# A change to a kernel

A Trainium2 kernel in raw Bass. Each change is traced through the code before it is run; then its result is given, and at the end why.

## The inputs

The reference program's inputs, by name, type and shape:

~~~text
x: float32 [3125, 256]
src: int32 [50000]
dst: int32 [50000]
edge_weight1: float32 [50000, 1]
L0_gnn_mW1: float32 [513, 256]
L0_gnn_mb1: float32 [256]
L0_gnn_ln_g: float32 [256]
L0_gnn_ln_b: float32 [256]
L0_gnn_mW2: float32 [256, 256]
L0_gnn_mb2: float32 [256]
L0_gnn_uW1: float32 [512, 256]
L0_gnn_ub1: float32 [256]
L0_gnn_uW2: float32 [256, 256]
L0_gnn_ub2: float32 [256]
L0_mix_Wqkv: float32 [1536, 256]
L0_mix_Wout: float32 [256, 512]
L0_mix_bout: float32 [256]
L0_ffn_gamma: float32 [256]
L0_ffn_beta: float32 [256]
L0_ffn_Wr: float32 [256, 8]
L0_ffn_br: float32 [8]
L0_ffn_W1: float32 [8, 256, 512]
L0_ffn_b1: float32 [8, 512]
L0_ffn_W2: float32 [8, 512, 256]
L0_ffn_b2: float32 [8, 256]
~~~

## The kernel

This version passes the check below. Parts that the changes do not touch are left out, as marked.

~~~python
import concourse.bass as bass
from concourse import mybir
from contextlib import ExitStack
F32 = mybir.dt.float32
F32R = mybir.dt.float32r
F16 = mybir.dt.float16
I32 = mybir.dt.int32
U32 = mybir.dt.uint32
U16 = mybir.dt.uint16
ALU = mybir.AluOpType
ACT = mybir.ActivationFunctionType
AX = mybir.AxisListType
EPS = 1e-5
ROUND = 12582912.0
RSQRT_MAGIC = 1597463007
class Steps:
    def __init__(self, engine, semaphore):
        self.engine, self.semaphore, self.count, self.turns = engine, semaphore, 0, None
    def did(self, instruction):
        instruction.then_inc(self.semaphore, 1)
        self.count += 1
    def join(self):
        self.engine.wait_ge(self.semaphore, self.count if self.turns is None else self.turns + self.count)
    def enter(self, index, first, per_turn):
        self.turns, self.start, self.per_turn = (index - first) * per_turn, self.count, per_turn
    def leave(self, trips):
        assert self.count - self.start == self.per_turn, (self.count, self.start)
        self.turns, self.count = None, self.start + self.per_turn * trips
def gps_layer(nc, x, src, dst, edge_weight1, mW1, mb1, ln_g, ln_b, mW2, mb2, uW1, ub1, uW2, ub2,
              Wqkv, Wout, bout, gamma, beta, Wr, br, W1, b1, W2, b2, out):
    N, D = x.shape
    E = src.shape[0]
    NP = 125
    NB = N // NP
    EC = E // NP
    KD = D // 128
    G = 2
    UE = 128 * G
    TURN = 10
    UNITS = -(-((E + NB * (UE - 1)) // UE) // TURN) * TURN
    TILES = UNITS * G
    HD = 64
    NQ = Wqkv.shape[0] // 3
    HEADS = NQ // HD
    QC = NQ // 128
    NE, _, HID = W1.shape
    HC = HID // 128
    TOPK = 2
    SLOT_TILES = (TOPK * N + NE * 127) // 128
    KT = TOPK * NB
    HR = NP + 2
    assert NP * NB == N and NP * EC == E and SLOT_TILES % 2 == 0 and D == 256
    dst_table = nc.dram_tensor("dst_table", [N, D], F32).ap()
    sorted_edges = nc.dram_tensor("sorted_edges", [128 * TILES, 4], F32).ap()
    expert_in = nc.dram_tensor("expert_in", [SLOT_TILES * 128, D], F32).ap()
    expert_out = nc.dram_tensor("expert_out", [SLOT_TILES * 128, D], F32).ap()
    ctx = ExitStack()
    with ctx:
        def sem(name):
            return ctx.enter_context(nc.semaphore(name))
        base = (nc.sbuf_base + 31) // 32 * 32
        place, size_of, filled, cursor = {}, {}, {}, [base]
        def region(name, size):
            place[name], size_of[name], filled[name] = cursor[0], size, 0
            cursor[0] += (size + 31) // 32 * 32
        def at(name, shape, dt, owner, byte=0):
            return nc.alloc_sbuf_tensor_at(name, shape, dt, offset=place[owner] + byte)
        def nbytes(shape, dt):
            n = {F16: 2, U16: 2}.get(dt, 4)
            for k in shape[1:]:
                n *= k
            return (n + 31) // 32 * 32
        def inside(name, shape, dt, owner):
            t = at(name, shape, dt, owner, filled[owner])
            filled[owner] += nbytes(shape, dt)
            assert filled[owner] <= size_of[owner], (owner, name, filled[owner])
            return t
        NODE = NB * D * 4
# ... lines 79 to 88 left out
        ctx.enter_context(nc.sbuf_tensor("arena", [128, (cursor[0] - base) // 4], F32))
# ... lines 90 to 95 left out
        recs = at("recs_t", [128, TILES, 4], F32, "edges")
# ... lines 97 to 108 left out
        d2_f = at("d2_f_t", [128, EC], F32, "blocks", 18432)
        unit_le = at("unit_le_t", [1, UNITS, NB], F16, "work")
        defaults = at("defaults_t", [128, TILES // 10, 4], F32, "blocks", 20480)
        bias_bc = at("bias_bc_t", [128, D], F32, "work", 32768)
        bout_bc = at("bout_bc_t", [128, D], F32, "work", 33792)
        unit_f = at("unit_f_t", [1, UNITS], F32, "work", 16384)
        wkv_nat = at("wkv_nat_t", [128, 2 * QC, D], F32, "work", 20480)
        wout_nat = at("wout_nat_t", [128, KD, NQ], F32, "work", 28672)
        dst_stage = [at(f"dst_stage{i}", [128, D], F32, "work", 1024 * i) for i in range(2)]
        kv_sq = at("kv_sq_t", [128, 2 * NQ], F32, "work", 2048)
        k_n = [at(f"k_n{i}", [128, NQ], F32, "work", 6144 + 2048 * i) for i in range(2)]
        v_n = [at(f"v_n{i}", [128, NQ], F32, "work", 10240 + 2048 * i) for i in range(2)]
        zero_rows = at("zero_rows_t", [128, 2048], F32, "src_lo")
        msg1 = at("msg1_t", [128, TURN, G, D], F32, "work")
        hotT = at("hotT_t", [128, 2, UE], F32R, "work", 20480)
        msg1n = at("msg1n_t", [128, 2, G, D], F32, "work", 22528)
        msg1T = at("msg1T_t", [128, 2, KD, UE], F32, "work", 26624)
        msg2 = at("msg2_t", [128, 2, G, D], F32, "work", 30720)
        aggT = [at(f"aggT{i}", [128, KD, 4, NP], F32, "work", 4096 * i) for i in range(2)]
        hidT = [at(f"hidT{i}", [128, KD, 4, NP], F32, "work", 8192 + 4096 * i) for i in range(2)]
        xm = at("xm_t", [128, NB, D], F32, "work")
        xmT = [at(f"xmT{i}", [128, KD, NP], F32, "work", NODE + 1024 * i) for i in range(2)]
        w1_sb = at("w1_sb_t", [128, NE, KD, HID], F32, "src_hi")
        b1_bc = at("b1_bc_t", [128, NE, HID], F32, "src_hi", 32768)
        w2_sb = at("w2_sb_t", [128, NE, HC, D], F32, "blocks")
        b2_bc = at("b2_bc_t", [128, NE, D], F32, "blocks", 32768)
        slot_x = [at(f"slot_x{i}", [128, D], F32, "work", 1024 * i) for i in range(4)]
        slot_xT = [at(f"slot_xT{i}", [128, KD, 128], F32, "work", 4096 + 1024 * i) for i in range(2)]
        slot_h = [at(f"slot_h{i}", [128, HID], F32, "work", 6144 + 2048 * i) for i in range(2)]
        slot_hT = [at(f"slot_hT{i}", [128, HC, 128], F32, "work", 10240 + 2048 * i) for i in range(2)]
        slot_y = [at(f"slot_y{i}", [128, D], F32, "work", 14336 + 1024 * i) for i in range(2)]
        pick = [at(f"pick{i}", [128, TOPK, D], F32, "work", 16384 + 2048 * i) for i in range(4)]
        w = lambda n, s, t=F32: inside(n, s, t, "weights")
        mw1_sb = w("mw1_sb", [128, KD, 2, D])
        w2c_raw = w("w2c_raw", [128, KD, D])
        w2c = w("w2c", [128, KD, D])
        hot = at("hot_t", [128, TURN, G, 128], F32, "weights", filled["weights"])
        wkvT = w("wkvT", [128, KD, 2 * NQ])
        wq_nat = w("wq_nat", [128, QC, D])
        woutT = w("woutT", [128, QC, D])
        mixP = w("mixP", [128, QC, D])
        uw1_sb = at("uw1_sb", [128, 2 * KD, D], F32, "weights", filled["weights"] - 4 * QC * D)
        mixP_byte = filled["weights"] - 4 * QC * D
        b2tmp = at("b2tmp", [1, D], F32, "weights", mixP_byte)
        b2lo = at("b2lo", [1, D], F32, "weights", mixP_byte + 1024)
        b2pair = at("b2pair", [2, D], F32, "work", 17408)
        mb2_row = at("mb2_row", [1, D], F32, "weights", mixP_byte + 2048)
        ones2f = at("ones2f", [2, 128], F32, "weights", mixP_byte + 3072)
        pos_i = at("pos_i_t", [128, EC], I32, "weights", filled["weights"])
        mixG = w("mixG", [128, KD, D])
        uw2_sb = w("uw2_sb", [128, KD, D])
        place["late"], size_of["late"], filled["late"] = place["weights"], 4096, 0
        s = lambda n, sh, t=F32: inside(n, sh, t, "small")
        ident = s("ident", [128, 128])
        iota = s("iota", [128, 256])
        earlier = s("earlier", [128, 128])
        ones = s("ones", [128, 128])
        bw = s("bw", [2, D])
        bw_sel = s("bw_sel", [2, 128])
        b2row = s("b2row", [2, D], F32R)
        ones2 = s("ones2", [2, 128], F32R)
        g_col = s("g_col", [128, KD])
        b_col = s("b_col", [128, KD])
# ... lines 172 to 186 left out
        unit_blk = s("unit_blk", [1, UNITS], I32)
# ... lines 188 to 226 left out
        ps = ctx.enter_context(nc.psum_tensor("ps", [128, 8, 512], F32))
        def bank(b, n=512, rows=128, first=0):
            return ps[0:rows, b, first:first + n]
        edges_in, x_in, mw1_in, bw_in = sem("edges_in"), sem("x_in"), sem("mw1_in"), sem("bw_in")
        wmix_in, small_in, upd_w_in, uw1_in = sem("wmix_in"), sem("small_in"), sem("upd_w_in"), sem("uw1_in")
        defaults_out, zeros_out, recs_in, b2row_in = sem("defaults_out"), sem("zeros_out"), sem("recs_in"), sem("b2row_in")
        consts, fills, ident_ok = sem("consts"), sem("fills"), sem("ident_ok")
        dve_step, act_step, pool_step = sem("dve_step"), sem("act_step"), sem("pool_step")
        wT_ps, wT_sb = sem("wT_ps"), sem("wT_sb")
        b2_ps, b2_hl, b2row_ok, ones2_ok, w2c_ok = sem("b2_ps"), sem("b2_hl"), sem("b2row_ok"), sem("ones2_ok"), sem("w2c_ok")
        rowcnt_ok, counts_ps, pos_ok, units_ok = sem("rowcnt_ok"), sem("counts_ps"), sem("pos_ok"), sem("units_ok")
        scattered = [sem(f"scattered{h}") for h in range(2)]
        var_ok, sd_ok, xn_ok, xnT_ps, xnT_sb = sem("var_ok"), sem("sd_ok"), sem("xn_ok"), sem("xnT_ps"), sem("xnT_sb")
        pads_ok, tab_ps, tab_sb, dst_sb = sem("pads_ok"), sem("tab_ps"), sem("tab_sb"), sem("dst_sb")
        dst_out = [sem(f"dst_out{i}") for i in range(2)]
        kv_ps, sq_sb, v_sb, ss_ok, kvsd_ok, kn_ok, dots_ps = (sem(n) for n in (
            "kv_ps", "sq_sb", "v_sb", "ss_ok", "kvsd_ok", "kn_ok", "dots_ps"))
        wkv_centered, diag_ok, mixP_ps, mixP_sb, mixG_ps, mixG_sb = (sem(n) for n in (
            "wkv_centered", "diag_ok", "mixP_ps", "mixP_sb", "mixG_ps", "mixG_sb"))
        row_in = [sem(f"row_in{k}") for k in range(TURN)]
        hot_ready, hotT_ps, hotT_sb, pre_ps, pre_sb, msg1_sb, msg1n_sb = (sem(n) for n in (
            "hot_ready", "hotT_ps", "hotT_sb", "pre_ps", "pre_sb", "msg1_sb", "msg1n_sb"))
        rstd_ok, newton_step = sem("rstd_ok"), sem("newton_step")
        msg1T_ps, msg1T_sb, msg2_ps, msg2_sb, sum_ps, sum_sb = (sem(n) for n in (
            "msg1T_ps", "msg1T_sb", "msg2_ps", "msg2_sb", "sum_ps", "sum_sb"))
        aggT_ps, aggT_sb, hid_ps, hid_sb, upd_ps, x2_ok = (sem(n) for n in (
            "aggT_ps", "aggT_sb", "hid_ps", "hid_sb", "upd_ps", "x2_ok"))
        var1_ok, sd1_ok, var2_ok, sd2_ok, xm_ok, xmT_ps, xmT_sb, logit_ps = (sem(n) for n in (
            "var1_ok", "sd1_ok", "var2_ok", "sd2_ok", "xm_ok", "xmT_ps", "xmT_sb", "logit_ps"))
        gap_ok, exp_ok, hotk_ok, route_ps, slots_ok, tile_ok, sent = (sem(n) for n in (
            "gap_ok", "exp_ok", "hotk_ok", "route_ps", "slots_ok", "tile_ok", "sent"))
        w1_in, w2_in = sem("w1_in"), sem("w2_in")
        slot_in = [sem(f"slot_in{k}") for k in range(4)]
        slot_out = [sem(f"slot_out{k}") for k in range(2)]
        sxT_ps, sxT_sb, sh_ps, sh_pre, sh_sb, shT_ps, shT_sb, sy_ps, sy_sb = (sem(n) for n in (
            "sxT_ps", "sxT_sb", "sh_ps", "sh_pre", "sh_sb", "shT_ps", "shT_sb", "sy_ps", "sy_sb"))
        pick_in = [sem(f"pick_in{k}") for k in range(4)]
        picked, final_ok, stored = sem("picked"), sem("final_ok"), sem("stored")
        N_CONST, N_FILL = 5, 2
        N_DST = [(NB + 1) // 2, NB // 2]
        SMALL = 9
        CH = [list(range(t, min(t + 4, NB))) for t in range(0, NB, 4)]
        LAST = UNITS + 8
        def here(m, count):
            return not isinstance(m, int) or 0 <= m < count
        def steps(engine, body, first, last, trips_lo, trips_hi, turn):
            for n in range(first, turn * trips_lo):
                body(n, n % turn)
            with engine.Fori(trips_lo, trips_hi) as i:
                for k in range(turn):
                    body(turn * i + k, k)
            for n in range(turn * trips_hi, last):
                body(n, n % turn)
        def after(engine, semaphore, count):
            if not isinstance(count, int) or count > 0:
                engine.wait_ge(semaphore, count)
        def registers(engine, table, first, count, largest):
            _, values = nc.values_load_multi_w_load_instructions(
                table[0:1, bass.ds(first, count)], engines=[engine], min_val=0, max_val=largest)
            return values
        def load_blocks(engine, blk, first, k):
            if k in (0, 4, 8) and here(first, UNITS):
                count = min(4, TURN - k)
                blk.update(zip(range(k, k + count), registers(engine, unit_blk, first, count, NB - 1)))
        def load_experts(engine, ex, n, k):
            if k == 0:
                for name, first in (("wide", n), ("late", n - 2)):
                    if isinstance(n, int):
                        low, high = max(first, 0), min(first + 4, SLOT_TILES)
                    else:
                        low, high = first, first + 4
                    if isinstance(n, int) and high <= low:
                        continue
                    count = high - low if isinstance(n, int) else 4
                    skip = low - first if isinstance(n, int) else 0
                    for j, v in enumerate(registers(engine, tile_e, low, count, NE - 1)):
                        ex[name, skip + j] = v
        block = ctx.enter_context(nc.Block())
        @block.sync
        def _(sp):
# ... lines 307 to 330 left out
            sp.dma_start(sorted_edges.rearrange("(p a b) f -> p a (b f)", p=128, a=reps),
                         defaults[:].rearrange("p b f -> p (b f)").unsqueeze(1)
                         .broadcast_to([128, reps, TILES // 10 * 4])).then_inc(defaults_out, 16)
            reps = SLOT_TILES * D // 2048
            sp.dma_start(expert_in.rearrange("(p s) d -> p (s d)", p=128).rearrange("p (a b) -> p a b", a=reps),
                         zero_rows[:].unsqueeze(1).broadcast_to([128, reps, 2048])).then_inc(zeros_out, 16)
            sp.wait_ge(b2_hl, 1)
            sp.dma_start(b2pair[1:2, :], b2lo[:]).then_inc(b2row_in, 16)
# ... lines 339 to 344 left out
            for h in range(2):
                sp.wait_ge(scattered[h], 16 * EC // 2)
            sp.dma_start(recs[:], sorted_edges.rearrange("(p t) f -> p t f", p=128)).then_inc(recs_in, 16)
            sp.wait_ge(pre_ps, UNITS)
            for e in range(NE):
# ... lines 350 to 358 left out
            def slots_step(n, k):
                after(sp, sxT_ps, n - 3)
                sp.dma_start(slot_x[k][:], expert_in[bass.ts(n, 128), :]).then_inc(slot_in[k], 16)
            steps(sp, slots_step, 0, SLOT_TILES, 1, SLOT_TILES // 4, 4)
            for g in range(5):
# ... lines 364 to 368 left out
        def _(pool):
# ... lines 370 to 391 left out
            def carry_wait(k):
                st.did(pool.tensor_tensor(fence[:, k:k + 1], eps_col[0:1, :], eps_col[0:1, :], ALU.add))
            def scatter_group(i):
                for h in range(2):
                    after(pool, scattered[h], i * 128)
                    st.did(pool.tensor_copy(scat_idx[0:NP, h, :], pos_i[0:NP, bass.ds(16 * i + 8 * h, 8)]))
                    st.did(pool.tensor_copy(scat_rec[0:NP, h], rec_sb[0:NP, bass.ds(16 * i + 8 * h, 8), :]))
                    st.join()
                    carry_wait(h)
                    for c in range(8):
                        pool.indirect_dma_start(
                            out=sorted_edges, out_offset=bass.IndirectOffsetOnAxis(scat_idx[0:NP, h, c:c + 1], 0),
                            in_=scat_rec[0:NP, h, c, :], in_offset=None).then_inc(scattered[h], 16)
# ... lines 405 to 413 left out
            HALF = TURN // 2
# ... lines 415 to 443 left out
            def slots_step(n, k):
                pool.wait_ge(sy_sb, n + 1)
                pool.dma_start(expert_out[bass.ts(n, 128), :], slot_y[k % 2][:]).then_inc(slot_out[k % 2], 16)
            steps(pool, slots_step, 0, SLOT_TILES, 1, SLOT_TILES // 4, 4)
            for i in range(2):
# ... lines 449 to 458 left out
        def _(pe):
            def turn(out_, in_, rows):
                return pe.transpose(out_, in_, ident[0:rows, 0:rows])
            pe.wait_ge(consts, N_CONST)
# ... lines 463 to 476 left out
            pe.matmul(bank(6, NB), earlier[0:NP, :], rowcnt[0:NP, :], start=True, stop=True)
            pe.matmul(bank(6, NB, first=32), ones[0:NP, :], rowcnt[0:NP, :], start=True, stop=True).then_inc(counts_ps, 1)
            pe.wait_ge(mw1_in, 32)
            pe.wait_ge(bw_in, 32)
            pe.wait_ge(wT_sb, KD + 1)
            pe.wait_ge(pads_ok, 1)
            def turn_xn(t):
                pe.wait_ge(xn_ok, t + 1)
                if t >= 2:
                    pe.wait_ge(xnT_sb, t - 1)
                for k in range(KD):
                    m = turn(bank(t % 2, NP, first=k * NP), xn[0:NP, t, k * 128:k * 128 + 128], NP)
                m.then_inc(xnT_ps, 1)
# ... lines 490 to 509 left out
            def dots(t):
                pe.wait_ge(kn_ok, t + 1)
                pe.wait_ge(v_sb, t + 1)
                for j in range(QC):
                    m = pe.matmul(bank(6, 128, first=128 * j), v_n[t % 2][0:NP, j * 128:j * 128 + 128],
                                  k_n[t % 2][0:NP, j * 128:j * 128 + 128], start=(t == 0 and j == 0), stop=(t == NB - 1),
                                  skip_group_check=True)
                m.then_inc(dots_ps, 1)
            for t in range(NB):
# ... lines 519 to 526 left out
                for h in range(2):
                    for k in range(KD):
                        m = pe.matmul(bank(b + h, NQ, rows=NP), xnT[:, t, k, 0:NP], wkvT[:, k, h * NQ:h * NQ + NQ],
                                      start=(k == 0), stop=(k == KD - 1))
                m.then_inc(kv_ps, 1)
# ... lines 532 to 535 left out
            for j in range(QC):
                m = pe.matmul(bank(j // 2, D, first=j % 2 * D), k_n[0][:, j * 128:j * 128 + 128], woutT[:, j, :],
                              start=True, stop=True)
            m.then_inc(mixP_ps, 1)
            pe.wait_ge(mixP_sb, 1)
            for c in range(KD):
                for j in range(QC):
                    m = pe.matmul(bank(2 + c, D), wq_nat[:, j, c * 128:c * 128 + 128], mixP[:, j, :],
                                  start=(j == 0), stop=(j == QC - 1))
                m.then_inc(mixG_ps, 1)
            pe.wait_ge(b2row_ok, 1)
            pe.wait_ge(ones2_ok, 1)
            pe.wait_ge(w2c_ok, 1)
            pe.wait_ge(mixG_sb, KD)
            pe.wait_ge(units_ok, 1)
            blk = {}
            def edge_step(n, k):
                load_blocks(mybir.EngineType.PE, blk, n, k)
                if here(n, UNITS):
                    after(pe, hotT_sb, n + 1)
                    after(pe, pre_sb, n - 1)
                    for j in range(G):
                        for first, table in ((True, src_hi), (False, src_lo)):
                            m = pe.matmul(bank(1 + k % 2, D, first=j * D), hotT[0:HR, k % 2, j * 128:j * 128 + 128],
                                          table[0:HR, bass.ts(blk[k], 1), :].rearrange("p a n -> p (a n)"),
                                          start=first, stop=not first)
                    m.then_inc(pre_ps, 1)
                m_ = n - 6
                if here(m_, UNITS):
                    pe.wait_ge(msg1n_sb, m_ + 1)
                    after(pe, msg1T_sb, m_ - 1)
                    for c in range(KD):
                        for j in range(G):
                            m = turn(bank(3 + k % 2, 128, first=c * UE + j * 128),
                                     msg1n[:, k % 2, j, c * 128:c * 128 + 128], 128)
                    m.then_inc(msg1T_ps, 1)
                m_ = n + 1
                if here(m_, UNITS):
                    pe.wait_ge(hot_ready, 2 * m_ + 2)
                    after(pe, hotT_sb, m_)
                    for j in range(G):
                        m = turn(bank(0, 128, rows=HR, first=j * 128), hot[:, (k + 1) % TURN, j, 0:HR], 128)
                    m.then_inc(hotT_ps, 1)
                m_ = n - 7
                if here(m_, UNITS):
                    pe.wait_ge(msg2_sb, m_ + 1)
                    after(pe, sum_sb, m_)
                    for j in range(G):
                        m = pe.matmul(bank(7, D, rows=NP), hot[:, (k - 7) % TURN, j, 0:NP], msg2[:, (k + 1) % 2, j, :],
                                      start=(j == 0), stop=(j == G - 1))
                    m.then_inc(sum_ps, 1)
                m_ = n - 6
                if here(m_, UNITS):
                    pe.wait_ge(msg1T_sb, m_ + 1)
                    after(pe, msg2_sb, m_ - 1)
                    for j in range(G):
                        o = bank(5 + k % 2, D, first=j * D)
                        pe.matmul(o, ones2[:], b2row[:], start=True, stop=False)
                        for c in range(KD):
                            m = pe.matmul(o, msg1T[:, k % 2, c, j * 128:j * 128 + 128], w2c[:, c, :],
                                          start=False, stop=(c == KD - 1))
                    m.then_inc(msg2_ps, 1)
            steps(pe, edge_step, -2, LAST, 1, UNITS // TURN - 1, TURN)
            pe.wait_ge(uw1_in, 16)
            pe.wait_ge(upd_w_in, 48)
            pe.wait_ge(sum_sb, UNITS)
            done = 0
            for c, blocks in enumerate(CH):
                nb = len(blocks)
                t0 = blocks[0]
                if c >= 1:
                    pe.wait_ge(aggT_sb, c)
                for k in range(KD):
                    for i, t in enumerate(blocks):
                        m = turn(bank(k, NP, first=i * NP), agg[0:NP, t, k * 128:k * 128 + 128], NP)
                m.then_inc(aggT_ps, 1)
                pe.wait_ge(aggT_sb, c + 1)
                if c >= 1:
                    pe.wait_ge(hid_sb, c)
                for f in range(KD):
                    o = bank(2 + f, nb * NP)
                    for k in range(KD):
                        pe.matmul(o, uw1_sb[:, k, f * 128:f * 128 + 128], xnT[:, t0:t0 + nb, k, 0:NP],
                                  start=(k == 0), stop=False)
                    for k in range(KD):
                        m = pe.matmul(o, uw1_sb[:, KD + k, f * 128:f * 128 + 128], aggT[c % 2][:, k, 0:nb, :],
# ... lines 622 to 634 left out
            def turn_xm(t):
                pe.wait_ge(xm_ok, t + 1)
                if t >= 2:
                    pe.wait_ge(xmT_sb, t - 1)
                for k in range(KD):
                    m = turn(bank(t % 2, NP, first=k * NP), xm[0:NP, t, k * 128:k * 128 + 128], NP)
                m.then_inc(xmT_ps, 1)
# ... lines 642 to 652 left out
            pe.matmul(bank(3, NE * KT, rows=NP), earlier[0:NP, 0:NP], flat, start=True, stop=True)
            pe.matmul(bank(4, NE * KT, rows=NP), ones[0:NP, 0:NP], flat, start=True, stop=True).then_inc(route_ps, 1)
            pe.wait_ge(w1_in, 16 * (NE + 1))
            pe.wait_ge(w2_in, 16 * (NE + 1))
# ... lines 657 to 659 left out
            def slots_step(n, k):
# ... lines 661 to 671 left out
                if here(m_, SLOT_TILES):
                    pe.wait_ge(slot_in[(k + 1) % 4], 16 * ((m_ - (k + 1) % 4) // 4) + 16 if isinstance(m_, int)
                               else (m_ - (k + 1) % 4) * 4 + 16)
                    after(pe, sxT_sb, m_)
# ... lines 676 to 696 left out
        def stage_dst(act, t):
            act.wait_ge(tab_ps, t + 1)
            if t >= 2:
                act.wait_ge(dst_out[t % 2], 16 * (t // 2))
            act.activation(dst_stage[t % 2][0:NP, :], bank(4 + t % 2, D, rows=NP), ACT.Copy).then_inc(dst_sb, 1)
        @block.scalar
        def _(act):
            A = act.activation
            act.wait_ge(wT_ps, 1)
            A(wkvT[:, 0, :], ps[:, 4:6, :].rearrange("p a n -> p (a n)"), ACT.Copy).then_inc(wT_sb, 1)
            act.wait_ge(wT_ps, 2)
            A(wkvT[:, 1, :], ps[:, 2:4, :].rearrange("p a n -> p (a n)"), ACT.Copy).then_inc(wT_sb, 1)
            act.wait_ge(wT_ps, 3)
            A(woutT[:].rearrange("p j n -> p (j n)"), ps[:, 0:2, :].rearrange("p a n -> p (a n)"), ACT.Copy)\
# ... lines 711 to 721 left out
            for t in range(NB):
# ... lines 723 to 727 left out
                if t >= 2:
                    act.wait_ge(dots_ps, t - 1)
                A(v_n[t % 2][0:NP, :], ps[0:NP, b + 1, :], ACT.Copy).then_inc(v_sb, 1)
                act.wait_ge(ss_ok, t + 1)
                A(kv_ss[0:NP, :], kv_ss[0:NP, :], ACT.Sqrt, bias=eps_col[0:NP, :], scale=1.0 / HD).then_inc(kvsd_ok, 1)
            act.wait_ge(mixP_ps, 1)
            act.wait_ge(b2row_in, 16)
            act.wait_ge(ones2_ok, 1)
            A(mixP[:].rearrange("p j n -> p (j n)"), ps[:, 0:2, :].rearrange("p a n -> p (a n)"), ACT.Copy)\
                .then_inc(mixP_sb, 1)
            for h in range(2):
                act.wait_ge(scattered[h], 16 * EC // 2)
            for c in range(KD):
                act.wait_ge(mixG_ps, c + 1)
                A(mixG[:, c, :], bank(2 + c, D), ACT.Copy, scale=1.0 / N).then_inc(mixG_sb, 1)
            def edge_step(n, k):
                m_ = n - 7
                if here(m_, UNITS):
                    act.wait_ge(msg2_ps, m_ + 1)
                    after(act, sum_ps, m_ - 1)
                    A(msg2[:, (k + 1) % 2].rearrange("p j n -> p (j n)"), bank(5 + (k + 1) % 2), ACT.Silu)\
                        .then_inc(msg2_sb, 1)
                m_ = n - 6
                if here(m_, UNITS):
                    act.wait_ge(msg1T_ps, m_ + 1)
                    after(act, msg2_ps, m_ - 1)
                    A(msg1T[:, k % 2].rearrange("p c n -> p (c n)"), bank(3 + k % 2), ACT.Copy)\
                        .then_inc(msg1T_sb, 1)
                m_ = n + 1
                if here(m_, UNITS):
                    act.wait_ge(hotT_ps, m_ + 1)
                    after(act, pre_ps, m_ - 1)
                    A(hotT[0:HR, (k + 1) % 2, :], bank(0, UE, rows=HR), ACT.Copy).then_inc(hotT_sb, 1)
                m_ = n - 5
                kk = (k - 5) % TURN
                if here(m_, UNITS):
                    act.wait_ge(rstd_ok, m_ // 2 + 1 if isinstance(m_, int) else pairs + (k - 5) // 2 + 1)
                    after(act, msg1T_ps, m_ - 1)
                    for j in range(G):
                        m = A(msg1n[:, (k + 1) % 2, j, :], msg1[:, kk, j, :], ACT.Identity,
                              bias=nw_b[:, kk, j:j + 1], scale=nw_y[:, kk, j:j + 1])
                    m.then_inc(msg1n_sb, 1)
                if here(n, UNITS):
                    act.wait_ge(pre_sb, n + 1)
                    v = msg1[:, k].rearrange("p j n -> p (j n)")
                    A(v, v, ACT.Silu).then_inc(msg1_sb, 1)
            pairs = 0
            for n in range(-2, TURN):
# ... lines 776 to 811 left out
            def slots_step(n, k):
                m_ = n + 1
                if here(m_, SLOT_TILES):
                    act.wait_ge(sxT_ps, m_ + 1)
                    after(act, sh_ps, m_ - 1)
                    for c in range(KD):
                        m = A(slot_xT[(k + 1) % 2][:, c, :], bank(0, 128, first=c * 128), ACT.Identity,
                              bias=beta_col[:, c:c + 1], scale=gamma_col[:, c:c + 1])
                    m.then_inc(sxT_sb, 1)
                if here(n, SLOT_TILES):
                    act.wait_ge(sh_pre, n + 1)
                    A(slot_h[k % 2][:], slot_h[k % 2][:], ACT.Gelu).then_inc(sh_sb, 1)
            steps(act, slots_step, -1, SLOT_TILES, 1, SLOT_TILES // 4 - 1, 4)
        @block.vector
        def _(dve):
            st = Steps(dve, dve_step)
            def step(ins):
                st.did(ins)
                st.join()
            R = slice(0, NP)
# ... lines 832 to 889 left out
            step(dve.tensor_copy(b2pair[0:1, :], b2row[0:1, :].bitcast(F32)))
            dve.tensor_tensor(b2lo[:], b2tmp[:], b2pair[0:1, :], ALU.subtract).then_inc(b2_hl, 1)
            dve.tensor_copy(ones2[:], ones2f[:]).then_inc(ones2_ok, 1)
            st.join()
            dve.memset(nw_t[:], 0.0).then_inc(w2c_ok, 1)
            step(dve.memset(xnT[:, :, :, NP:128], 0.0))
            dve.memset(nw_t[:], 0.0).then_inc(pads_ok, 1)
            dve.wait_ge(x_in, 16)
            def block_stats(t):
                step(dve.bn_stats(stats[R, t, :], res[R, t, :]))
                st.did(dve.bn_aggr(meanvar[R, t, :], stats[R, t, :]))
# ... lines 901 to 910 left out
            for t in range(NB):
                dve.tensor_scalar(xn[R, t, :], res[R, t, :], meanvar[R, t, 0:1], rstd[R, t:t + 1],
                                  ALU.subtract, ALU.mult).then_inc(xn_ok, 1)
            dve.wait_ge(zeros_out, 16)
            for t in range(NB):
# ... lines 916 to 923 left out
            dve.tensor_tensor(heads, heads, wmean[:].unsqueeze(2).broadcast_to([128, KD * 2 * HEADS, HD]),
                              ALU.subtract).then_inc(wkv_centered, 1)
            dve.wait_ge(b2row_in, 16)
            dve.tensor_copy(b2row[:], b2pair[:]).then_inc(b2row_ok, 1)
            dve.wait_ge(upd_w_in, 48)
            step(dve.tensor_tensor(bias_bc[:], bias_bc[:], bout_bc[:], ALU.add))
            for t in range(NB):
# ... lines 931 to 942 left out
                dve.tensor_tensor(k_n[t % 2][R].rearrange("p (h d) -> p h d", d=HD),
                                  ps[R, b, :].rearrange("p (h d) -> p h d", d=HD),
                                  kv_rs[R].unsqueeze(2).broadcast_to([NP, HEADS, HD]), ALU.mult).then_inc(kn_ok, 1)
                st.did(dve.tensor_tensor(res[R, t, :], res[R, t, :], xn[R, t, :], ALU.add))
            dve.wait_ge(dots_ps, NB)
# ... lines 948 to 955 left out
            nw = Steps(dve, newton_step)
            def rstd_step(q, s, pair_exists):
                if not pair_exists:
                    return
                nw.join()
                y = (nw_i[:].bitcast(F32), nw_1[:], nw_2[:], nw_y[:, s:s + 2, :])
                r, part = divmod(q - 3, 3)
                if q == 0:
                    m = dve.tensor_scalar(nw_v[:], emv[:, s:s + 2, :, 1], EPS, None, ALU.add)
                elif q == 1:
                    m = dve.tensor_scalar(nw_i[:], nw_v[:].bitcast(I32), 1, None, ALU.logical_shift_right)
                elif q == 2:
                    m = dve.tensor_scalar(nw_i[:], nw_i[:], -1.0, float(RSQRT_MAGIC), ALU.mult, ALU.add)
                elif q == 12:
                    m = dve.scalar_tensor_tensor(nw_b[:, s:s + 2, :], emv[:, s:s + 2, :, 0], -1.0, y[3],
                                                 ALU.mult, ALU.mult)
                    m.then_inc(rstd_ok, 1)
                    return
                elif part == 0:
                    m = dve.tensor_tensor(nw_s[:], y[r], y[r], ALU.mult)
                elif part == 1:
                    m = dve.scalar_tensor_tensor(nw_s[:], nw_s[:], -0.5, nw_v[:], ALU.mult, ALU.mult)
                else:
                    m = dve.scalar_tensor_tensor(y[r + 1], nw_s[:], 1.5, y[r], ALU.add, ALU.mult)
                nw.did(m)
            def edge_step(n, k, turn_rows):
                behind = 3 if k % 2 else 4
                first_q = 1 if k % 2 else 7
                pair_on = here(n - behind, UNITS)
                slot = (k - behind) % TURN
                load_blocks(mybir.EngineType.DVE, blk, n - 8, k)
                m_ = n - 8
                if here(m_, UNITS):
                    dve.wait_ge(sum_ps, m_ + 1)
                    after(dve, sum_sb, m_)
                    a = agg[0:NP, bass.ts(blk[k], 1), :].rearrange("p a n -> p (a n)")
                    dve.tensor_tensor(a, a, bank(7, D, rows=NP), ALU.add).then_inc(sum_sb, 1)
                rstd_step(first_q, slot, pair_on)
                m_ = n + 2
                kk = (k + 2) % TURN
                if here(m_, UNITS):
                    after(dve, sum_ps, m_ - TURN + 1)
                    r = recs[:, bass.ds(G * m_, G), :]
                    dve.tensor_tensor(hot[:, kk, :, 0:NP], iota[:, 0:NP].unsqueeze(1).broadcast_to([128, G, NP]),
                                      r[:, :, 1:2].broadcast_to([128, G, NP]), ALU.is_equal).then_inc(hot_ready, 1)
                    dve.tensor_copy(hot[:, kk, :, NP:HR], r[:, :, 2:4]).then_inc(hot_ready, 1)
                rstd_step(first_q + 1, slot, pair_on)
                if here(n, UNITS):
                    dve.wait_ge(pre_ps, n + 1)
                    dve.wait_ge(row_in[k], turn_rows)
                    v = msg1[:, k].rearrange("p j n -> p (j n)")
                    dve.tensor_tensor(v, bank(1 + k % 2), v, ALU.add).then_inc(pre_sb, 1)
                rstd_step(first_q + 2, slot, pair_on)
                m_ = n - 1
                kk = (k - 1) % TURN
                if here(m_, UNITS):
                    dve.wait_ge(msg1_sb, m_ + 1)
                    st.did(dve.bn_stats(est[:, kk, 0, :], msg1[:, kk, 0, :]))
                rstd_step(first_q + 3, slot, pair_on)
                if here(m_, UNITS):
                    st.did(dve.bn_stats(est[:, kk, 1, :], msg1[:, kk, 1, :]))
                rstd_step(first_q + 4, slot, pair_on)
                if here(m_, UNITS):
                    st.join()
                rstd_step(first_q + 5, slot, pair_on)
                if here(m_, UNITS):
                    for j in range(G):
                        st.did(dve.bn_aggr(emv[:, kk, j, :], est[:, kk, j, :]))
                    if k % 2 == 0:
                        st.join()
                        rstd_step(0, (k - 2) % TURN, True)
            dve.wait_ge(recs_in, 16)
            for n in range(-2, TURN):
                edge_step(n, n % TURN, 32)
            with dve.Fori(1, UNITS // TURN - 1) as i:
                st.enter(i, 1, TURN * 2 * G)
                nw.enter(i, 1, TURN // 2 * 12)
                for k in range(TURN):
                    edge_step(TURN * i + k, k, 32 * i + 32)
            st.leave(UNITS // TURN - 2)
            nw.leave(UNITS // TURN - 2)
            for n in range(UNITS - TURN, LAST):
                edge_step(n, n % TURN, 32 * (n // TURN) + 32)
            for t in range(NB):
                dve.wait_ge(upd_ps, t + 1)
                dve.tensor_tensor(res[R, t, :], res[R, t, :], bank(4 + t % 4, D, rows=NP), ALU.add).then_inc(x2_ok, 1)
                if t >= 1:
                    dve.wait_ge(x2_ok, t)
# ... lines 1044 to 1057 left out
            for t in range(NB):
                dve.tensor_scalar(xm[R, t, :], res[R, t, :], meanvar[R, t, 0:1], rstd[R, t:t + 1],
                                  ALU.subtract, ALU.mult).then_inc(xm_ok, 1)
            dve.wait_ge(logit_ps, NB)
            step(dve.tensor_tensor(logits[R], bank(2, NB * NE, rows=NP).rearrange("p (t e) -> p t e", e=NE),
# ... lines 1063 to 1068 left out
            st.join()
            dve.tensor_tensor(wtmp[R], top_v[R, :, 1], top_v[R, :, 0], ALU.subtract).then_inc(gap_ok, 1)
            for k in range(TOPK):
                st.did(dve.tensor_copy(top_f[R, k, :], top_e[R, :, k]))
# ... lines 1073 to 1147 left out
_INS = ['x', 'src', 'dst', 'edge_weight1', 'L0_gnn_mW1', 'L0_gnn_mb1', 'L0_gnn_ln_g', 'L0_gnn_ln_b', 'L0_gnn_mW2',
# ... lines 1149 to 1151 left out
def kernel(**inputs):
# ... lines 1153 to 1158 left out
    for name in _INS:
        a = _np.ascontiguousarray(inputs[name])
        arrays[f"in_{name}_dram"] = a
        args.append(nc.dram_tensor(f"in_{name}_dram", a.shape, _mybir.dt.from_np(a.dtype), kind="ExternalInput").ap())
    out = nc.dram_tensor("out_0_dram", inputs["x"].shape, _mybir.dt.float32, kind="ExternalOutput").ap()
# ... lines 1164 to 1167 left out
~~~

## The check

Each version is built for the chip and then run in the instruction-level simulator with its race detector on. The run must end, and the outputs must be finite and agree with the reference within bounds. A version can fail by a data race, a semaphore race, a deadlock, NaN or inf, wrong values, a read of memory that it has not written, or a refusal by the build. The simulator fills memory that was never written with NaN and refuses most reads of bytes that still belong to an earlier tile. The race detector takes semaphore waits and drains, with what follows from them, as order. Queue order serves between TensorE's matmuls and transposes, except in the row-tile case below; on another engine it does not order a compute instruction's write after an earlier compute instruction's read, whatever the distance. It also counts as data races, when nothing orders them, two engines on one PSUM bank and 32-partition quadrant, reads included; two matmuls from different row tiles of one tiling mode into one bank and quadrant; and two Pool instructions in which different Q7 cores both read or both write the same 16 partitions, the cores being counted from each operand's start partition. A wait on an engine's compute instruction covers its earlier compute instructions. Most reads of SBUF or PSUM bytes last written under another tensor's name are refused, padding included.

## Change 1, to the kernel above

~~~diff
--- before.py
+++ after.py
@@ -122,7 +122,8 @@
         msg1 = at("msg1_t", [128, TURN, G, D], F32, "work")
         hotT = at("hotT_t", [128, 2, UE], F32R, "work", 20480)
         msg1n = at("msg1n_t", [128, 2, G, D], F32, "work", 22528)
-        msg1T = at("msg1T_t", [128, 2, KD, UE], F32, "work", 26624)
+        msg1T_hi = at("msg1T_hi_t", [128, 2, KD, UE], F32R, "work", 26624)
+        msg1T_lo = at("msg1T_lo_t", [128, 2, KD, UE], F32R, "weights")
         msg2 = at("msg2_t", [128, 2, G, D], F32, "work", 30720)
         aggT = [at(f"aggT{i}", [128, KD, 4, NP], F32, "work", 4096 * i) for i in range(2)]
         hidT = [at(f"hidT{i}", [128, KD, 4, NP], F32, "work", 8192 + 4096 * i) for i in range(2)]
@@ -145,6 +146,8 @@
         hot = at("hot_t", [128, TURN, G, 128], F32, "weights", filled["weights"])
         wkvT = w("wkvT", [128, KD, 2 * NQ])
         wq_nat = w("wq_nat", [128, QC, D])
+        w2_hi = at("w2_hi_t", [128, KD, D], F32R, "weights", filled["weights"])
+        w2_lo = at("w2_lo_t", [128, KD, D], F32R, "weights", filled["weights"] + 2048)
         woutT = w("woutT", [128, QC, D])
         mixP = w("mixP", [128, QC, D])
         uw1_sb = at("uw1_sb", [128, 2 * KD, D], F32, "weights", filled["weights"] - 4 * QC * D)
@@ -247,8 +250,8 @@
         hot_ready, hotT_ps, hotT_sb, pre_ps, pre_sb, msg1_sb, msg1n_sb = (sem(n) for n in (
             "hot_ready", "hotT_ps", "hotT_sb", "pre_ps", "pre_sb", "msg1_sb", "msg1n_sb"))
         rstd_ok, newton_step = sem("rstd_ok"), sem("newton_step")
-        msg1T_ps, msg1T_sb, msg2_ps, msg2_sb, sum_ps, sum_sb = (sem(n) for n in (
-            "msg1T_ps", "msg1T_sb", "msg2_ps", "msg2_sb", "sum_ps", "sum_sb"))
+        msg1T_ps, msg1T_sb, msg1T_lo_sb, w2_split, msg2_ps, msg2_sb, sum_ps, sum_sb = (sem(n) for n in (
+            "msg1T_ps", "msg1T_sb", "msg1T_lo_sb", "w2_split", "msg2_ps", "msg2_sb", "sum_ps", "sum_sb"))
         aggT_ps, aggT_sb, hid_ps, hid_sb, upd_ps, x2_ok = (sem(n) for n in (
             "aggT_ps", "aggT_sb", "hid_ps", "hid_sb", "upd_ps", "x2_ok"))
         var1_ok, sd1_ok, var2_ok, sd2_ok, xm_ok, xmT_ps, xmT_sb, logit_ps = (sem(n) for n in (
@@ -266,7 +269,7 @@
         N_DST = [(NB + 1) // 2, NB // 2]
         SMALL = 9
         CH = [list(range(t, min(t + 4, NB))) for t in range(0, NB, 4)]
-        LAST = UNITS + 8
+        LAST = UNITS + 9
         def here(m, count):
             return not isinstance(m, int) or 0 <= m < count
         def steps(engine, body, first, last, trips_lo, trips_hi, turn):
@@ -282,12 +285,16 @@
                 engine.wait_ge(semaphore, count)
         def registers(engine, table, first, count, largest):
             _, values = nc.values_load_multi_w_load_instructions(
-                table[0:1, bass.ds(first, count)], engines=[engine], min_val=0, max_val=largest)
+                table[0:1, bass.ds(first, count)], engines=[engine], min_val=0, max_val=largest,
+                skip_runtime_bounds_check_because="the table is written with a minimum against its largest index")
             return values
-        def load_blocks(engine, blk, first, k):
-            if k in (0, 4, 8) and here(first, UNITS):
-                count = min(4, TURN - k)
-                blk.update(zip(range(k, k + count), registers(engine, unit_blk, first, count, NB - 1)))
+        def load_blocks(engine, blk, first, k, count):
+            if isinstance(first, int):
+                skip = max(0, -first)
+                first, k, count = first + skip, k + skip, min(count - skip, UNITS - first - skip)
+                if count <= 0:
+                    return
+            blk.update(zip(range(k, k + count), registers(engine, unit_blk, first, count, NB - 1)))
         def load_experts(engine, ex, n, k):
             if k == 0:
                 for name, first in (("wide", n), ("late", n - 2)):
@@ -545,12 +552,22 @@
                 m.then_inc(mixG_ps, 1)
             pe.wait_ge(b2row_ok, 1)
             pe.wait_ge(ones2_ok, 1)
-            pe.wait_ge(w2c_ok, 1)
+            pe.wait_ge(w2_split, 1)
             pe.wait_ge(mixG_sb, KD)
             pe.wait_ge(units_ok, 1)
             blk = {}
             def edge_step(n, k):
-                load_blocks(mybir.EngineType.PE, blk, n, k)
+                m_ = n - 6
+                if here(m_, UNITS):
+                    pe.wait_ge(msg1n_sb, m_ + 1)
+                    after(pe, msg1T_lo_sb, m_ - 1)
+                    for c in range(KD):
+                        for j in range(G):
+                            m = turn(bank(3 + k % 2, 128, first=c * UE + j * 128),
+                                     msg1n[:, k % 2, j, c * 128:c * 128 + 128], 128)
+                    m.then_inc(msg1T_ps, 1)
+                if k == 0:
+                    load_blocks(mybir.EngineType.PE, blk, n, 0, 3)
                 if here(n, UNITS):
                     after(pe, hotT_sb, n + 1)
                     after(pe, pre_sb, n - 1)
@@ -560,15 +577,6 @@
                                           table[0:HR, bass.ts(blk[k], 1), :].rearrange("p a n -> p (a n)"),
                                           start=first, stop=not first)
                     m.then_inc(pre_ps, 1)
-                m_ = n - 6
-                if here(m_, UNITS):
-                    pe.wait_ge(msg1n_sb, m_ + 1)
-                    after(pe, msg1T_sb, m_ - 1)
-                    for c in range(KD):
-                        for j in range(G):
-                            m = turn(bank(3 + k % 2, 128, first=c * UE + j * 128),
-                                     msg1n[:, k % 2, j, c * 128:c * 128 + 128], 128)
-                    m.then_inc(msg1T_ps, 1)
                 m_ = n + 1
                 if here(m_, UNITS):
                     pe.wait_ge(hot_ready, 2 * m_ + 2)
@@ -576,24 +584,32 @@
                     for j in range(G):
                         m = turn(bank(0, 128, rows=HR, first=j * 128), hot[:, (k + 1) % TURN, j, 0:HR], 128)
                     m.then_inc(hotT_ps, 1)
-                m_ = n - 7
+                m_ = n - 8
                 if here(m_, UNITS):
                     pe.wait_ge(msg2_sb, m_ + 1)
                     after(pe, sum_sb, m_)
                     for j in range(G):
-                        m = pe.matmul(bank(7, D, rows=NP), hot[:, (k - 7) % TURN, j, 0:NP], msg2[:, (k + 1) % 2, j, :],
+                        m = pe.matmul(bank(7, D, rows=NP), hot[:, (k - 8) % TURN, j, 0:NP], msg2[:, k % 2, j, :],
                                       start=(j == 0), stop=(j == G - 1))
                     m.then_inc(sum_ps, 1)
-                m_ = n - 6
+                if k in (1, 5):
+                    load_blocks(mybir.EngineType.PE, blk, n + 2, k + 2, 4 if k == 1 else 3)
+                m_ = n - 7
                 if here(m_, UNITS):
                     pe.wait_ge(msg1T_sb, m_ + 1)
                     after(pe, msg2_sb, m_ - 1)
+                    o = [bank(5 + (k + 1) % 2, D, first=j * D) for j in range(G)]
+                    part = lambda t, j, c: t[:, (k + 1) % 2, c, j * 128:j * 128 + 128]
                     for j in range(G):
-                        o = bank(5 + k % 2, D, first=j * D)
-                        pe.matmul(o, ones2[:], b2row[:], start=True, stop=False)
+                        pe.matmul(o[j], ones2[:], b2row[:], start=True, stop=False)
                         for c in range(KD):
-                            m = pe.matmul(o, msg1T[:, k % 2, c, j * 128:j * 128 + 128], w2c[:, c, :],
-                                          start=False, stop=(c == KD - 1))
+                            for w2 in (w2_hi, w2_lo):
+                                pe.matmul(o[j], part(msg1T_hi, j, c), w2[:, c, :], start=False, stop=False)
+                        if j == 0:
+                            pe.wait_ge(msg1T_lo_sb, m_ + 1)
+                        for c in range(KD):
+                            m = pe.matmul(o[j], part(msg1T_lo, j, c), w2_hi[:, c, :], start=False,
+                                          stop=(c == KD - 1))
                     m.then_inc(msg2_ps, 1)
             steps(pe, edge_step, -2, LAST, 1, UNITS // TURN - 1, TURN)
             pe.wait_ge(uw1_in, 16)
@@ -741,17 +757,17 @@
                 act.wait_ge(mixG_ps, c + 1)
                 A(mixG[:, c, :], bank(2 + c, D), ACT.Copy, scale=1.0 / N).then_inc(mixG_sb, 1)
             def edge_step(n, k):
-                m_ = n - 7
+                m_ = n - 8
                 if here(m_, UNITS):
                     act.wait_ge(msg2_ps, m_ + 1)
                     after(act, sum_ps, m_ - 1)
-                    A(msg2[:, (k + 1) % 2].rearrange("p j n -> p (j n)"), bank(5 + (k + 1) % 2), ACT.Silu)\
+                    A(msg2[:, k % 2].rearrange("p j n -> p (j n)"), bank(5 + k % 2), ACT.Silu)\
                         .then_inc(msg2_sb, 1)
                 m_ = n - 6
                 if here(m_, UNITS):
                     act.wait_ge(msg1T_ps, m_ + 1)
                     after(act, msg2_ps, m_ - 1)
-                    A(msg1T[:, k % 2].rearrange("p c n -> p (c n)"), bank(3 + k % 2), ACT.Copy)\
+                    A(msg1T_hi[:, k % 2].rearrange("p c n -> p (c n)"), bank(3 + k % 2), ACT.Copy)\
                         .then_inc(msg1T_sb, 1)
                 m_ = n + 1
                 if here(m_, UNITS):
@@ -983,22 +999,21 @@
                 first_q = 1 if k % 2 else 7
                 pair_on = here(n - behind, UNITS)
                 slot = (k - behind) % TURN
-                load_blocks(mybir.EngineType.DVE, blk, n - 8, k)
-                m_ = n - 8
+                if k == 0:
+                    load_blocks(mybir.EngineType.DVE, blk, n - 9, 0, 4)
+                m_ = n - 9
                 if here(m_, UNITS):
                     dve.wait_ge(sum_ps, m_ + 1)
                     after(dve, sum_sb, m_)
                     a = agg[0:NP, bass.ts(blk[k], 1), :].rearrange("p a n -> p (a n)")
                     dve.tensor_tensor(a, a, bank(7, D, rows=NP), ALU.add).then_inc(sum_sb, 1)
                 rstd_step(first_q, slot, pair_on)
-                m_ = n + 2
-                kk = (k + 2) % TURN
-                if here(m_, UNITS):
-                    after(dve, sum_ps, m_ - TURN + 1)
-                    r = recs[:, bass.ds(G * m_, G), :]
-                    dve.tensor_tensor(hot[:, kk, :, 0:NP], iota[:, 0:NP].unsqueeze(1).broadcast_to([128, G, NP]),
-                                      r[:, :, 1:2].broadcast_to([128, G, NP]), ALU.is_equal).then_inc(hot_ready, 1)
-                    dve.tensor_copy(hot[:, kk, :, NP:HR], r[:, :, 2:4]).then_inc(hot_ready, 1)
+                if here(n - 6, UNITS):
+                    dve.wait_ge(msg1T_sb, n - 5)
+                    after(dve, msg2_ps, n - 7)
+                    dve.tensor_tensor(msg1T_lo[:, k % 2].rearrange("p c n -> p (c n)"), bank(3 + k % 2),
+                                      msg1T_hi[:, k % 2].bitcast(F32).rearrange("p c n -> p (c n)"), ALU.subtract)\
+                       .then_inc(msg1T_lo_sb, 1)
                 rstd_step(first_q + 1, slot, pair_on)
                 if here(n, UNITS):
                     dve.wait_ge(pre_ps, n + 1)
@@ -1015,15 +1030,29 @@
                 if here(m_, UNITS):
                     st.did(dve.bn_stats(est[:, kk, 1, :], msg1[:, kk, 1, :]))
                 rstd_step(first_q + 4, slot, pair_on)
+                m_ = n + 2
+                kk = (k + 2) % TURN
+                if here(m_, UNITS):
+                    after(dve, sum_ps, m_ - TURN + 1)
+                    rec = recs[:, bass.ds(G * m_, G), :]
+                    dve.tensor_tensor(hot[:, kk, :, 0:NP], iota[:, 0:NP].unsqueeze(1).broadcast_to([128, G, NP]),
+                                      rec[:, :, 1:2].broadcast_to([128, G, NP]), ALU.is_equal).then_inc(hot_ready, 1)
+                    dve.tensor_copy(hot[:, kk, :, NP:HR], rec[:, :, 2:4]).then_inc(hot_ready, 1)
+                m_ = n - 1
+                kk = (k - 1) % TURN
                 if here(m_, UNITS):
                     st.join()
                 rstd_step(first_q + 5, slot, pair_on)
                 if here(m_, UNITS):
                     for j in range(G):
                         st.did(dve.bn_aggr(emv[:, kk, j, :], est[:, kk, j, :]))
-                    if k % 2 == 0:
-                        st.join()
-                        rstd_step(0, (k - 2) % TURN, True)
+                if k in (1, 5):
+                    load_blocks(mybir.EngineType.DVE, blk, n - 6, k + 3, 4 if k == 1 else 2)
+                if here(m_, UNITS) and k % 2 == 0:
+                    st.join()
+                    rstd_step(0, (k - 2) % TURN, True)
+            step(dve.tensor_copy(w2_hi[:], w2c[:]))
+            dve.tensor_tensor(w2_lo[:], w2c[:], w2_hi[:].bitcast(F32), ALU.subtract).then_inc(w2_split, 1)
             dve.wait_ge(recs_in, 16)
             for n in range(-2, TURN):
                 edge_step(n, n % TURN, 32)
~~~

### Trace

1. The diff in order:
 - `msg1T` (work, byte 26624) becomes `msg1T_hi` F32R; new `msg1T_lo` F32R sits at weights byte 0.
 - New `w2_hi` and `w2_lo` follow `wq_nat` in "weights".
 - New semaphores `msg1T_lo_sb` and `w2_split`.
 - `LAST` becomes UNITS + 9.
 - `registers` skips the runtime bounds check; `load_blocks` takes a count.
 - PE waits `w2_split` instead of `w2c_ok`; the msg1T transposes move first, msg2 moves to unit n-7, the sum to n-8.
 - ACT: Silu to n-8, and its msg1T copy writes hi.
 - DVE: agg add to n-9, new lo subtraction for n-6, hot writes later, split register loads, and w2 split before the `recs_in` wait.

2. Placement of the F32R message. D=256 and KD=2, so `msg1T_lo` is 2·2·256·4 = 4096 bytes, exactly `mw1_sb`. The first lo write is DVE n=6, behind `dve.wait_ge(msg1T_sb, n - 5)`. ACT raises that after PE's `msg1T_ps`, much later in PE order than the table matmuls. The Trainium skill's TensorE page says matmuls complete in program order, so the reads of `mw1_sb` are over. The "late" region shares these bytes; its tensors are left out, so their write times cannot be checked.

3. Placement of w2. The shape checks of the code (`wkvT` holds 2·NQ across `ps[:, 4:6, :]`, 1024 columns) give NQ=512, QC=4. `woutT` is 4·256·4 = 4096 bytes and starts where `w2_hi` starts. `w2_hi` takes its first 2048 bytes, `w2_lo` the rest. `hot` is 10·2·128·4 = 10240 bytes against `wkvT` 8192 plus `wq_nat` 4096, so it ends before `w2_hi`. `uw1_sb` starts at `mixP`, after `woutT`. So the only former tenant is `woutT`.

4. Who still reads `woutT` when DVE writes? PE does, in `k_n[0][:, j * 128:j * 128 + 128], woutT[:, j, :]`, then `m.then_inc(mixP_ps, 1)`. DVE's writes are `step(dve.tensor_copy(w2_hi[:], w2c[:]))` and the subtraction into `w2_lo`. The last printed DVE wait on PE before them is `dve.wait_ge(dots_ps, NB)`. `dots_ps` is raised by matmuls that PE issues before the mixP ones, so it covers no read of `woutT`. The `recs_in` wait comes after the writes.

5. Could the data flow close it? mixP needs `k_n[0]` as stationary operand, whose preparation is named `diag_ok`; a signal from DVE to PE would order PE after DVE, not the reverse. PE's `wait_ge(w2_split, 1)` stands after the mixG matmuls, so it protects the new readers but not the old ones. ACT waits `mixP_ps`, and DVE waits nothing of ACT's from that point in printed lines. Lines 948 to 955 are left out; a wait on `mixP_ps` or `mixG_ps` there would close this, and none is shown. The old code had little need of one: hot slots 8 and 9, which cover half of `wq_nat`, are first written at n=6 and 7, after `pre_ps` waits. This is an open write-after-read, with the wrong operand for mixP as the physical effect.

6. The initialisation of the new operands. `w2c` is DVE's, joined before `w2c_ok`; `w2_hi` is joined by `step` before `w2_lo` reads it through a bitcast of the same tensor. PE's wait on `w2_split` covers both. The ACT write to `woutT` precedes through `wT_sb`, PE and `dots_ps`.

7. Register loads. DVE k=0 loads units n-9.. into 0–3; k=1 gives first n-6 into 4–7; k=5 gives n-6 into 8–9. At n=5, first=-1, skip 1, so blk[9]=unit 0, used at n=9. In the epilogue n=UNITS+5 loads unit UNITS-1 into blk[8], used at n=UNITS+8, the last trip. PE loads 0–2 at k=0, 3–6 at k=1 and 7–9 at k=5, each before use. All indices stay in range.

8. Banks 3 and 4. At n=20, PE writes unit 14 to bank 3 after `msg1T_lo_sb` ≥ 13, so DVE has finished unit 12, itself after ACT (`msg1T_sb` ≥ 13). DVE reads bank 3 only after `msg1T_sb` ≥ 15, so ACT and DVE never meet there. ACT rewrites hi after `msg1T_ps` ≥ 15, which follows DVE's read, and `msg2_ps` ≥ 13. The lo buffer also waits `msg2_ps` ≥ 13, covering units 0–12. Closed.

9. Banks 5, 6 and 7. At n=20 PE writes unit 13 in bank 6 after `msg2_sb` ≥ 12 (unit 11 read). ACT reads unit 12 in bank 5 after `msg2_ps` ≥ 13. Sum unit 12 waits `sum_sb` ≥ 12 and `msg2_sb` ≥ 13. The msg2 slot is reused after `sum_ps` ≥ 11, covering unit 10. Closed.

10. Does the hot slot wait now cycle? DVE n=20 writes unit 22 in slot 2 after `sum_ps` ≥ 13, the sum of unit 12, which PE does at n=20. PE at n=20 needs hot unit 21 (DVE n=19), hotT 20 (ACT n=19), lo 13 (DVE n=19) and msg2 12 (ACT n=20's first act, fed by PE n=19). None waits for DVE n=20. DVE's `msg1T_sb` ≥ 15 needs PE's first block at n=20, fed by msg1n 14 from ACT n=19 and rstd from DVE n=18. No cycle.

11. Last trips. The sum of UNITS-1 falls at n=UNITS+7, its agg add at UNITS+8, within `LAST`. Per-turn counts stay 2·G per unit for `st` and 12 per pair for `nw`. The lo subtraction has one PSUM input and one SBUF input, legal for VectorE. The three products hi·hi, hi·lo and lo·hi keep the precision, and each `start=True` opens after the previous group ended.

12. The pipeline is consistently shifted and its accesses close. The remaining fault is the `w2_hi`/`w2_lo` write over `woutT`, unordered with PE's mixP matmuls in every printed line. Without a hidden wait in lines 948–955 this is unordered on every schedule, so the detector is expected to report it before the edge loop. The late tensors are a lesser unknown. The forecast is a data race.

Verdict before the run: it fails with a data race (chance of passing: 35 in 100).

### Result

The version read memory that it had not written, or went out of bounds.

~~~text
RuntimeError: Attempt to read data for sbuf tensor woutT_125 (id: 83) accessed memory that's potentially conflicting with
  - w2_hi_t_123 (line 67, 
~~~

## Trying a fix

Step 4 found this fault: the refused read of `woutT_125` is the mixP matmul's, and `w2_hi_t_123` is DVE's early copy over it; the message is cut after "line 67". DVE needs `mixP_ps` ≥ 1 before `w2_hi`; that also covers `w2_lo`.

~~~diff
--- before.py
+++ after.py
@@ -1052,4 +1052,5 @@
                     st.join()
                     rstd_step(0, (k - 2) % TURN, True)
+            dve.wait_ge(mixP_ps, 1)
             step(dve.tensor_copy(w2_hi[:], w2c[:]))
             dve.tensor_tensor(w2_lo[:], w2c[:], w2_hi[:].bitcast(F32), ALU.subtract).then_inc(w2_split, 1)
~~~

`mixP_ps` is raised by the last mixP matmul, so both DVE writes follow every printed read of `woutT`. PE raises it before it waits for `w2_split`, so the printed waits form no cycle, and no semaphore count changes. What remains is a second fault behind the first: the left-out tensors of "late" share the bytes of `msg1T_lo`, and the left-out tails of the loops cannot be checked. A pass is more likely than not. Chance of passing: 80 in 100.

The patched version passed the check.

The pass confirms that ordering DVE's copy after mixP removes the refusal; the patched version was not run on a chip. This cures the fault, with one wait and no part of the change lost. The overlap that it removes, of the split of `w2c` with the mixP matmuls, was the fault itself. The second fault feared in the "late" bytes did not show, though most of the lines that use its left-out tensors stay unprinted.

## Why change 1 failed

The rule that decides is the check's own: most reads of SBUF or PSUM bytes last written under another tensor's name are refused. Before the change no printed line wrote this area after ACT had filled `woutT`, so mixP needed no guard behind it. On a chip the harm is real though not run: the Trainium skill's overview calls unsynchronised concurrent access a real hazard, and mixP could multiply by pieces of `w2c`.

The trace in hindsight. Steps 3 to 5 reached the cause. Step 12 went wrong in naming the result: "the detector is expected to report it before the edge loop". It assumed a race report and did not ask which access runs first.

Step 5 had already noted that `diag_ok` is named as preparing `k_n[0]`. If PE waits on it in the lines left out, mixP likely starts late, while nothing printed holds DVE's copy back. Step 5 rightly named the missing order as a write-after-read. In the run the write came first, so the read was refused by its tensor's name.

The slots, register loads and bank counts of steps 7 to 9 recount correctly. Step 10 is wrong in "None waits for DVE n=20": PE's sum of unit 12 at n=20 waits `sum_sb` ≥ 12, and DVE adds unit 11 at n=20. That add comes before DVE's hot write and needs only the sum from PE n=19, so the conclusion of no cycle holds.

To carry over. When a new tensor is laid over a buffer that is still to be read, look for a wait, direct or through other engines, that puts the first write after the last read. If nothing orders the two, expect this check to refuse the read by the old name, as here where the write ran first, or to report a data race.
